# A change to a kernel

A Trainium2 kernel in raw Bass. Each change is traced through the code before it is run; then its result is given, and at the end why.

## The inputs

From the reference program:

~~~python
kernel_name = 'mk_perceiver_d2_seqx_r2_e4c3b0'
~~~

The reference program's inputs, by name, type and shape:

~~~text
x: float32 [1, 512, 512]
ctx_1024: float32 [1, 8192, 512]
mask_BxS2_bk0: bool [1, 8192]
mask_Bx1xSxS2_ik1: int32 [1, 1, 512, 8192]
L0_xattn_Wq: float32 [512, 512]
L0_xattn_bq: float32 [512]
L0_xattn_Wkv: float32 [1024, 512]
L0_xattn_bkv: float32 [1024]
L0_xattn_qn_w: float32 [32]
L0_xattn_qn_b: float32 [32]
L0_xattn_kn_w: float32 [32]
L0_xattn_kn_b: float32 [32]
L0_xattn_Wo: float32 [512, 512]
L0_xattn_bo: float32 [512]
L0_attn_w_qkv: float32 [512, 1536]
L0_attn_b_qkv: float32 [1536]
L0_attn_w_out: float32 [512, 512]
L0_attn_b_out: float32 [512]
L0_ffn_router: float32 [512, 8]
L0_ffn_W1: float32 [8, 512, 2048]
L0_ffn_W2: float32 [8, 2048, 512]
L1_xattn_Wq: float32 [512, 512]
L1_xattn_bq: float32 [512]
L1_xattn_Wk: float32 [512, 512]
L1_xattn_bk: float32 [512]
L1_xattn_Wv: float32 [512, 512]
L1_xattn_bv: float32 [512]
L1_xattn_Wo: float32 [512, 512]
L1_xattn_bo: float32 [512]
L1_attn_cantor_coords: float32 [1024]
L1_attn_Wq: float32 [512, 512]
L1_attn_Wk: float32 [512, 512]
L1_attn_Wv: float32 [512, 512]
L1_attn_Wo: float32 [512, 512]
L1_attn_bo: float32 [512]
L1_ffn_Wg: float32 [512, 8]
L1_ffn_W1: float32 [8, 512, 1024]
L1_ffn_W2: float32 [8, 1024, 512]
~~~

## The kernel

This version passes the check below. Parts that the changes do not touch are left out, as marked.

~~~python
from contextlib import ExitStack
import numpy as np
import concourse.bass as bass
from concourse import mybir
F32 = mybir.dt.float32
BF16 = mybir.dt.bfloat16
I32 = mybir.dt.int32
U8 = mybir.dt.uint8
ALU = mybir.AluOpType
ACT = mybir.ActivationFunctionType
AX = mybir.AxisListType
P = 128
D = 512
T = 512
NQ = T // P
DC = D // P
H = 16
HD = D // H
G = P // HD
S2 = 8192
KB = 512
NB = S2 // KB
KT_ = KB // P
E = 8
NR = 15
SCALE = float(HD) ** -0.5
NEG = -1.0e30
# ... lines 28 to 33 left out
C_N0, C_L0, C_N1, C_L1, C_NR, C_E, C_M = 0, 1, 32, 33, 64, 65, 81
def consts():
# ... lines 36 to 44 stand in the diff
         "chunk_cols": np.tile(p[None, :] // HD == p[None, :] % HD // (HD // DC), (P, 1)) * 1.0,
         "head_cols": (p[:, None] // HD == p[None, :] % G) / HD,
# ... lines 47 to 53 stand in the diff
    count = np.zeros((T, T))
    for off in range(-WINDOW, WINDOW):
        np.add.at(count, (i, np.clip(i + off, 0, T - 1)), 1.0)
    window = np.where(count > 0, np.log(np.maximum(count, 1.0)), NEG)
# ... lines 58 to 62 left out
def in_parts(a):
    bf = mybir.dt.np(BF16)
    parts = []
    for _ in range(3):
        parts.append(a.astype(bf))
        a = a - parts[-1].astype(np.float32)
# ... lines 69 to 81 stand in the diff
                            for q in range(NQ)]
            self.queries_of = [(max(0, P * k - WINDOW) if fixed else 0, min(T, P * k + P + WINDOW) if fixed else P * k + P)
                               for k in range(KT_)]
        self.order = list(range(KT_))[::-1] if fixed == 0 else list(range(KT_))
        self.bq, self.bk, self.bv = [f"{name}_b{x}" if name != "L1a" else "zero" for x in "qkv"]
# ... lines 87 to 93 left out
def wait_alone(eng, sem, value):
    eng.wait_ge(sem, value)
    eng.sem_inc(UNWAITED[0], 1)
# ... lines 97 to 100 left out
    for j, sem in enumerate(fresh):
# ... lines 102 to 122 left out
def active_blocks(nc, m, tag, count):
    weights_loaded = m.sem(tag + "_wk")
    steps_done, products_done, loaded = m.sem(tag + "_dve"), m.sem(tag + "_pe"), m.sem(tag + "_loaded")
    F, POS, LST = m.small[0:NB, 80:81], m.small[0:NB, 82:83], m.small[0:NB, 84:84 + NB]
    with nc.Block() as block:
# ... lines 128 to 160 left out
        def _(pe):
# ... lines 162 to 164 left out
            t.matmul(m.bank[2][0:NB, 0:1], m.upto[0:NB, 0:NB], F, start=True, stop=True).then_inc(products_done, 1)
            pe.wait_ge(steps_done, 9)
            t.matmul(m.bank[3][0:1, 0:1], m.ones[0:NB, 0:1], F, start=True, stop=True)
            t.matmul(m.bank[3][0:1, 1:1 + NB], m.index[0:NB, 0:1], LST, start=True, stop=True).then_inc(products_done, 1)
def unmasked_blocks(nc, m, tag, unmasked, count):
# ... lines 170 to 176 stand in the diff
            v.tensor_reduce(RF, unmasked, AX.X, ALU.max).then_inc(steps_done, 1)
            dve.wait_ge(steps_done, 1)
            v.tensor_scalar(m.RA[:, :], RF, 0.0, None, ALU.is_gt).then_inc(steps_done, 1)
            v.tensor_scalar(RF, RF, 0.0, None, ALU.is_le).then_inc(steps_done, 1)
            v.tensor_scalar(unmasked, unmasked, 0.0, None, ALU.is_gt).then_inc(steps_done, 1)
            dve.wait_ge(products_done, 1)
            v.tensor_reduce(F, m.bank[0][0:NB, 0:5], AX.X, ALU.add).then_inc(steps_done, 1)
            v.tensor_copy(m.RAROW[:, :], m.bank[1][:, :]).then_inc(steps_done, 1)
            dve.wait_ge(steps_done, 6)
            v.tensor_scalar(m.RN[:, :], m.RA[:, :], NEG, None, ALU.mult).then_inc(steps_done, 1)
            v.tensor_scalar(m.RNROW[:, :], m.RAROW[:, :], NEG, None, ALU.mult).then_inc(steps_done, 1)
            dve.wait_ge(steps_done, 8)
            v.tensor_scalar(F, F, 0.0, None, ALU.is_gt).then_inc(steps_done, 1)
            dve.wait_ge(products_done, 2)
            v.tensor_copy(POS, m.bank[2][0:NB, 0:1]).then_inc(steps_done, 1)
            dve.wait_ge(steps_done, 10)
            v.tensor_scalar(LST, m.ramp[0:NB, 1:NB + 1], POS, F, ALU.is_equal, ALU.mult).then_inc(steps_done, 1)
            dve.wait_ge(products_done, 3)
            v.tensor_copy(m.CTL[0:1, count:count + 1 + NB], m.bank[3][0:1, 0:1 + NB]).then_inc(steps_done, 1)
            dve.wait_ge(steps_done, 12)
        @staticmethod
        def tensor(pe):
            t = nc.tensor
            pe.wait_ge(steps_done, 4)
            for q in range(NQ):
                t.matmul(m.bank[0][0:NB, 0:1], unmasked[:, q, :], m.ones[:, 0:1], start=q == 0, stop=q == NQ - 1)
            for q in range(NQ):
                t.matmul(m.bank[0][0:NB, 1 + q:2 + q], m.ones[:, 0:NB], RF[:, q:q + 1], start=False, stop=True,
                         skip_group_check=True)
            for q in range(NQ):
                last = t.matmul(m.bank[1][:, q * P:(q + 1) * P], m.RA[:, q:q + 1].to_broadcast([P, P]), m.ident[:, :],
                                start=True, stop=True)
            last.then_inc(products_done, 1)
            pe.wait_ge(steps_done, 9)
            t.matmul(m.bank[2][0:NB, 0:1], m.upto[0:NB, 0:NB], F, start=True, stop=True).then_inc(products_done, 1)
            pe.wait_ge(steps_done, 11)
            t.matmul(m.bank[3][0:1, 0:1], m.ones[0:NB, 0:1], F, start=True, stop=True)
            t.matmul(m.bank[3][0:1, 1:1 + NB], m.index[0:NB, 0:1], LST, start=True, stop=True).then_inc(products_done, 1)
    return Parts
def normalised_rows(nc, m, tag):
    steps_done, std_ready, transposed, copied = m.sem(tag + "_ln"), m.sem(tag + "_ln_sqrt"), m.sem(tag + "_ln_tr"), m.sem(tag + "_ln_xnt")
# ... lines 218 to 221 left out
        def vector(dve):
            v = nc.vector
            for t in range(NQ):
                v.bn_stats(ST[:, 6 * t:6 * t + 6], m.X[:, t, :]).then_inc(steps_done, 1)
            dve.wait_ge(steps_done, 4)
            for t in range(NQ):
                v.bn_aggr(MV[:, 2 * t:2 * t + 2], ST[:, 6 * t:6 * t + 6]).then_inc(steps_done, 1)
            dve.wait_ge(steps_done, 8)
            v.tensor_scalar(SD, MV.rearrange("p (t k) -> p t k", k=2)[:, :, 1], 1e-5, None, ALU.add).then_inc(steps_done, 1)
            dve.wait_ge(std_ready, 1)
            v.reciprocal(SD, SD).then_inc(steps_done, 1)
            dve.wait_ge(steps_done, 10)
            for t in range(NQ):
                v.tensor_scalar(m.XN[:, t, :], m.X[:, t, :], MV[:, 2 * t:2 * t + 1], SD[:, t:t + 1],
                                ALU.subtract, ALU.mult).then_inc(steps_done, 1)
# ... lines 237 to 252 left out
        def tensor(pe):
            pe.wait_ge(steps_done, 14)
            for c in range(DC):
                for t in range(NQ):
                    last = nc.tensor.transpose(m.bank[c][:, t * P:(t + 1) * P], m.XN[:, t, c * P:(c + 1) * P], m.ident[:, :])
                last.then_inc(transposed, 1)
    return Parts
def centre(dve, v, W, MW, steps_done, k):
    Wg = W[:, :, :].rearrange("p c (h f) -> p (c h) f", f=HD)
    v.tensor_reduce(MW, Wg, AX.X, ALU.add).then_inc(steps_done, 1)
    dve.wait_ge(steps_done, k + 1)
    v.tensor_scalar(MW, MW, 1.0 / HD, None, ALU.mult).then_inc(steps_done, 1)
    dve.wait_ge(steps_done, k + 2)
    v.tensor_tensor(Wg, Wg, MW.unsqueeze(2).to_broadcast([P, DC * H, HD]), ALU.subtract).then_inc(steps_done, 1)
    return k + 3
def rows(g, n=HD):
    return slice(HD * g, HD * g + n)
def row_maxima(nc, m, L):
# ... lines 271 to 276 stand in the diff
    steps_done, centred = m.sem(n + "_dve"), m.sem(n + "_centred")
# ... lines 278 to 291 left out
    count_loaded, counted = [m.sem(f"{n}_count_mask{u}") for u in range(4)], m.sem(n + "_counted")
# ... lines 293 to 310 left out
    B = raised(nc, m, dyn, {context_loaded: 16, k_projected: DC, k_read: DC, keys_final: DC} if begun else {})
# ... lines 312 to 319 left out
    def block_of(eng, j):
        at = slice(L.count + 1 + j, L.count + 2 + j) if isinstance(j, int) else bass.ds(j + (L.count + 1), 1)
        return bass.ds(eng.value_load(m.CTL[0:1, at], min_val=0, max_val=NB - 1), 1)
    with nc.Block() as block:
# ... lines 324 to 395 left out
        def _(pe):
# ... lines 397 to 497 left out
                    project_queries(c, d)
# ... lines 499 to 504 stand in the diff
            if norm:
                for j, b in enumerate((L.bq, L.bk)):
                    last = t.matmul(m.bank[5][:, 4 * j:4 * j + 4], m.gmean[:, :], m.vec(b), start=True, stop=True)
# ... lines 508 to 556 left out
        def _(act):
            nb = blocks_to_do(act, m, L)
            a = nc.scalar
            def count(i, u):
# ... lines 561 to 704 left out
        def _(dve):
# ... lines 706 to 711 left out
            def scale(before, at):
                for half in range(2):
                    dve.wait_ge(scores_ready, before + 2 * at + half + 1)
                    s = m.KW[:, 2 * half:2 * half + 2, :]
                    v.tensor_tensor(s, s, m.pair[(2 * at + half) % 3], ALU.mult).then_inc(scores_taken, 1)
            def maxima(i, ahead):
                if dyn:
                    dve.wait_ge(scores_taken, first_pair(i))
                    dve.wait_ge(mask_loaded, i * 16 + 16 + B)
                    if L.row_mask:
                        dve.wait_ge(mask_summed, i * NQ + B)
# ... lines 723 to 729 stand in the diff
                    dve.wait_ge(mask_loaded, 16)
                for at, k in enumerate(order if ahead else range(NS)):
# ... lines 732 to 760 left out
            if norm:
                v.memset(m.EPS[:, :], 1e-6).then_inc(steps_done, 1)
                for b in ("qn_w", "qn_b"):
                    v.tensor_scalar(m.vec(b), m.vec(b), SCALE, None, ALU.mult).then_inc(steps_done, 1)
# ... lines 765 to 767 left out
            elif not dyn:
                v.tensor_scalar(m.vec(L.bq), m.vec(L.bq), SCALE, None, ALU.mult).then_inc(steps_done, 1)
            else:
# ... lines 771 to 776 stand in the diff
            if norm:
# ... lines 778 to 813 left out
def shifts(nc, m, L):
    n = L.name
    steps_done, transposed, cleared, shifts_written = (m.sem(n + x) for x in ("_shift_dve", "_shift_tr", "_shift_zero", "_shift_copied"))
    R, PART = m.small[:, 0:64], m.MXB
    parts = m.NMX.rearrange("p (a w) -> p a w", w=HD)
    class Parts:
# ... lines 820 to 828 left out
        def vector(dve):
            v = nc.vector
            v.tensor_scalar(R, m.MX[:, :], -1.0, None, ALU.mult).then_inc(steps_done, 1)
            dve.wait_ge(cleared, 2)
            k = 1
            for j in range(3):
                dve.wait_ge(steps_done, k)
                v.tensor_copy(PART[:, :], R).then_inc(steps_done, 1)
                dve.wait_ge(steps_done, k + 1)
                v.tensor_copy(parts[:, :, j], PART[:, :]).then_inc(steps_done, 1)
                v.tensor_tensor(R, R, PART[:, :], ALU.subtract).then_inc(steps_done, 1)
                k += 3
            if L.row_mask:
                F = m.small[0:1, 64:64 + NB]
                dve.wait_ge(transposed, 1)
                v.tensor_reduce(F, m.bank[4][0:1, 0:NQ * NB].rearrange("p (t b) -> p b t", b=NB), AX.X, ALU.add).then_inc(steps_done, 1)
                dve.wait_ge(steps_done, 11)
                v.tensor_scalar(m.CTL[0:1, C_M:C_M + NB], F, 0.0, None, ALU.is_lt).then_inc(steps_done, 1)
            for c in (0, 2):
                dve.wait_ge(transposed, c + 1 + L.row_mask)
                v.tensor_copy(m.SHIFT[:, c, :], m.bank[c]).then_inc(shifts_written, 1)
# ... lines 850 to 855 left out
        def tensor(pe):
            if L.row_mask:
                nc.tensor.matmul(m.bank[4][0:1, 0:NQ * NB], m.ones[:, 0:1], m.SUMS[:, :, :], start=True, stop=True).then_inc(transposed, 1)
            pe.wait_ge(steps_done, 10)
            for c in range(DC):
                for q in range(NQ):
                    at = (q * DC + c) * P
# ... lines 863 to 874 stand in the diff
    class Parts:
        @staticmethod
        def load_output_weights(sp):
            sp.dma_start(WO[:, :, :], m.d[L.wo].rearrange("(c p) n -> p c n", p=P)).then_inc(m.wo_loaded, 16)
            sp.dma_start(m.RAROWS[:, :], m.d["bo"][L.bo]).then_inc(m.wo_loaded, 16)
        @staticmethod
        def tensor(pe, sum_taken, sums, added_up, additions):
# ... lines 882 to 889 left out
            for half in HALVES:
                pe.wait_ge(inverted, 1 + (half is HALVES[1]))
# ... lines 892 to 896 left out
            def project(q, c):
                return t.matmul(m.bank[OUT[q]], m.OACC[:, c, q * P:(q + 1) * P], WO[:, c, :], start=c == 0, stop=c == DC - 1)
            def turn(q):
                pe.wait_ge(steps_done, STEPS * q + STEPS)
# ... lines 901 to 907 stand in the diff
                project(q, 0)
            for q in range(NQ):
                for c in range(1, DC):
                    if q == 0:
# ... lines 912 to 920 stand in the diff
            for q in range(NQ):
                nc.gpsimd.tensor_tensor(m.X[:, q, :], m.X[:, q, :], m.RAROWS[:, :], ALU.add).then_inc(x_added, 1)
# ... lines 923 to 941 left out
        def vector(dve):
            v = nc.vector
            dve.wait_ge(denominators, 1)
            for half in HALVES:
                v.reciprocal(INV[:, half], m.bank[0][:, half]).then_inc(inverted, 1)
            for c in range(DC):
                dve.wait_ge(spread, DC + c + 1)
                v.tensor_tensor(m.OACC[:, c, :], m.OACC[:, c, :], m.bank[SPREAD[c]], ALU.mult).then_inc(normalised, 1)
            dve.wait_ge(x_added, NQ)
            for q in range(NQ):
                dve.wait_ge(output_ready, q + 1)
                v.tensor_tensor(m.X[:, q, :], m.X[:, q, :], m.bank[OUT[q]], ALU.add).then_inc(x_added, 1)
                dve.wait_ge(x_added, NQ + q + 1)
                v.bn_stats(ST[:, 6 * q:6 * q + 6], m.X[:, q, :]).then_inc(steps_done, 1)
                dve.wait_ge(steps_done, STEPS * q + 1)
                v.bn_aggr(MV[:, 2 * q:2 * q + 2], ST[:, 6 * q:6 * q + 6]).then_inc(steps_done, 1)
                dve.wait_ge(steps_done, STEPS * q + 2)
                v.tensor_scalar(SD[:, q:q + 1], MV[:, 2 * q + 1:2 * q + 2], 1e-5, None, ALU.add).then_inc(steps_done, 1)
                dve.wait_ge(std_ready, q + 1)
                v.reciprocal(SD[:, q:q + 1], SD[:, q:q + 1]).then_inc(steps_done, 1)
                dve.wait_ge(steps_done, STEPS * q + 4)
# ... lines 963 to 968 stand in the diff
    slots_cleared, next_loaded = m.sem(L.name + "_slots"), m.sem(L.name + "_next")
# ... lines 970 to 974 left out
    steps = [(c, k) for c in range(DC) for k in range(KT_)]
    NS = len(steps)
    dyn = L.fixed is None
    kt = L.order
    whole = dyn and not L.row_mask
# ... lines 980 to 986 stand in the diff
        @block.sync
        def _(sp):
            nb = blocks_to_do(sp, m, L)
            def load_mask(j):
                b = sp.value_load(m.CTL[0:1, (bass.ds(j + (L.count + 1), 1) if not isinstance(j, int) else slice(j + L.count + 1, j + L.count + 2))],
                                  min_val=0, max_val=NB - 1)
                if L.row_mask:
                    sp.dma_start(m.MI[:, :, :], m.d["mask_k"][bass.ds(b, 1)].rearrange("a p t k -> (a p) t k")).then_inc(mask_loaded, 16)
                else:
                    sp.dma_start(m.KMW[:, :], m.d["keymask"][bass.ds(b, 1)].to_broadcast([P, KB // 4])).then_inc(mask_loaded, 16)
# ... lines 997 to 1025 left out
        def _(pe):
            nb = blocks_to_do(pe, m, L)
            t = nc.tensor
            def times_values(i, s):
# ... lines 1030 to 1034 left out
                for g in range(G):
                    h = G * c + g
                    last = t.matmul(m.bank[6 + c % 2][rows(g), q0:q1], m.V[:, kt[k], HD * h:HD * h + HD],
                                    m.PE_[:, s % NP, g, q0:q1], start=k == 0, stop=k == KT_ - 1,
                                    skip_group_check=not dyn)
                last.then_inc(product_done, 1)
            def scores(i, s, masked):
# ... lines 1042 to 1047 left out
                ks = slice(kt[k] * P, (kt[k] + 1) * P)
# ... lines 1049 to 1128 left out
        def _(dve):
            nb = blocks_to_do(dve, m, L)
            v = nc.vector
            def bias(i, kb):
                dve.wait_ge(mask_loaded, i * 16 + 16 + B)
                if L.row_mask:
                    v.scalar_tensor_tensor(m.MBK[:, kb, :], m.MI[:, kb, :], 1.0, m.RNROW[:, :],
# ... lines 1136 to 1142 stand in the diff
                    dve.wait_ge(product_done, i * NS + KT_ * c + KT_ + BP)
                    if dyn:
                        dve.wait_ge(added_up, i * DC + c + BA)
                        v.tensor_tensor(m.OACC[:, c, :], m.OACC[:, c, :], m.bank[6 + c % 2], ALU.add).then_inc(added_up, 1)
# ... lines 1147 to 1172 left out
def attention(nc, m, L, weights):
    row_maxima(nc, m, L)
    weighted_values(nc, m, L, weights)
def mixture(nc, m, tag, w1, w2, F, RS, probs, relu2, following=None):
    NF = F // KB
    XTRA = RS - P
# ... lines 1179 to 1185 stand in the diff
    activated, hidden_copied, extra_ready, extra_copied = (m.sem(tag + x) for x in ("_sigmoid", "_act", "_extra", "_extra_in"))
    extra_summed, output_copied, extra_output_copied = (m.sem(tag + x) for x in ("_folded", "_yout", "_yextra"))
    output_stored, extra_stored = m.sem(tag + "_ystored"), m.sem(tag + "_xstored")
    B = raised(nc, m, True)
    x_added = m.sem(tag + "_xadd")
    s = m.small
    LG = s[:, 0:32]
    ONE = [s[:, 32:64], s[:, 64:96]]
    T1, T2 = s[:, 96:128], s[:, 128:160]
    MM = [s[:, 160:164], s[:, 164:168]]
    IX, AA, BB = s[:, 168:172], s[:, 172:176], s[:, 176:180]
    SM = s[:, 180:212]
    NE, RD, CU = s[0:E, 212:213], s[0:E, 213:214], s[0:E, 214:215]
    LE = s[0:E, 216:232]
    RK = s[:, 232:264]
    def r3(x):
        return x.rearrange("p (t e) -> p t e", e=E)
    def bc(x):
        return x.unsqueeze(2).to_broadcast([P, NQ, E])
    ramp8 = m.ramp[:, 0:E].unsqueeze(1).to_broadcast([P, NQ, E])
# ... lines 1206 to 1209 left out
    ROWS, ROWSX = m.CT[:, 0, :], m.CT[0:XTRA, 1, :]
    XE = m.KF[:, :, :].rearrange("p c n -> p (c n)")[:, 0:DC * RS].rearrange("p (c n) -> p c n", n=RS)
    EX = m.V[:, :, :].rearrange("p c n -> p (c n)")[:, 0:8 * RS].rearrange("p (a b n) -> p a b n", a=2, b=2)
# ... lines 1213 to 1218 stand in the diff
    slots = (NR + 1) * RS
    XS, YS = (t[0:slots, :].rearrange("(r s) d -> r s d", s=RS) for t in (m.XS, m.YS))
    with nc.Block() as block:
        @block.vector
        def _(dve):
            v = nc.vector
            m.steps = 0
            def do(ins):
# ... lines 1227 to 1234 stand in the diff
                m.mark["exp"] = m.steps
                dve.wait_ge(exp_ready, 1)
                do(v.tensor_reduce(AA, r3(LG), AX.X, ALU.add))
# ... lines 1238 to 1240 left out
            for k in range(2):
# ... lines 1242 to 1247 left out
                if k == 0:
                    do(v.scalar_tensor_tensor(T1, ONE[0], LOWEST, LG, ALU.mult, ALU.add))
            do(v.tensor_tensor(SM, ONE[0], ONE[1], ALU.add))
            m.mark["selected"] = m.steps
# ... lines 1252 to 1271 stand in the diff
            for k in range(2):
                do(v.tensor_tensor(T2, RK, ONE[k], ALU.mult))
# ... lines 1274 to 1283 stand in the diff
                do(v.tensor_scalar(AA, AA, 1e-8, None, ALU.add))
                do(v.reciprocal(BB, AA))
                do(v.tensor_tensor(GW[:, :, 0], MM[0], BB, ALU.mult))
                do(v.tensor_tensor(GW[:, :, 1], MM[1], BB, ALU.mult))
            else:
                dve.wait_ge(exp_ready, 1)
                do(v.tensor_scalar(BB, AA, 1.0, None, ALU.add))
# ... lines 1291 to 1301 stand in the diff
                        out = HS[:, 4 * k:4 * k + 4, :].rearrange("p (a b) n -> p a (b n)", a=2)
                        ex = EX[:, k % 2]
                        if relu2:
# ... lines 1305 to 1307 left out
                            v.tensor_tensor(out, ex, ex, ALU.mult).then_inc(hidden_copied, 1)
                        else:
                            dve.wait_ge(activated, i * NF + k + 1 + B)
                            v.tensor_tensor(out, ex, hidden[k % 2], ALU.mult).then_inc(hidden_copied, 1)
# ... lines 1312 to 1319 left out
            for q in range(NQ):
                for k in range(2):
# ... lines 1322 to 1325 left out
                    v.scalar_tensor_tensor(m.X[:, q, :], GY[:, j, :], m.GW[:, j:j + 1], m.X[:, q, :],
                                           ALU.mult, ALU.add).then_inc(x_added, 1)
            dve.wait_ge(x_added, 2 * NQ)
        @block.sync
        def _(sp):
            def load_w1(e, k):
# ... lines 1332 to 1359 stand in the diff
                            wait_alone(sp, hidden_ready[k], i + 1 + B)
                            load_w1(e, k)
# ... lines 1362 to 1368 stand in the diff
            for q in range(NQ):
                for k in range(2):
                    j = 2 * q + k
                    nc.gpsimd.indirect_dma_start(m.XS[:, :], bass.IndirectOffsetOnAxis(ap=m.GSI[:, j:j + 1], axis=0),
                                                 m.XN[:, q, :], None).then_inc(scattered, 16)
            pool.wait_ge(steps_done, m.mark["listed"])
            nr = pool.value_load(m.CTL[0:1, C_NR:C_NR + 1], min_val=0, max_val=NR)
            if XTRA:
                wait_alone(pool, extra_stored, nr * 16 + B)
            wait_alone(pool, output_stored, nr * 16 + B)
            for q in range(NQ):
                for k in range(2):
                    j = 2 * q + k
                    nc.gpsimd.indirect_dma_start(GY[:, j, :], None, m.YS[:, :],
                                                 bass.IndirectOffsetOnAxis(ap=m.GSI[:, j:j + 1], axis=0)).then_inc(gathered[j], 16)
            pool.wait_ge(gathered[2 * NQ - 1], 16)
        @block.scalar
        def _(act):
            act.wait_ge(steps_done, m.mark["exp"])
            if probs:
# ... lines 1389 to 1395 stand in the diff
                    if not relu2:
                        for k in range(NF):
# ... lines 1398 to 1403 stand in the diff
                    wait_alone(act, output_copied, i + 1 + B)
                    act.dma_start(YS[bass.ds(i, 1), 0:P, :].rearrange("a s d -> (a s) d"), Y).then_inc(output_stored, 16)
                    if XTRA:
                        wait_alone(act, extra_output_copied, i + 1 + B)
                        act.dma_start(YS[bass.ds(i, 1), P:RS, :].rearrange("a s d -> (a s) d"), YX).then_inc(extra_stored, 16)
            if following:
                act.wait_ge(tokens_copied, nr + 1 + B)
                for c in range(DC):
                    act.wait_ge(next_keys, c + 1)
                    nc.scalar.activation(m.KF[:, c, :], m.bank[c], ACT.Identity,
                                         bias=m.vec(following.bk)[:, c:c + 1]).then_inc(next_copied, 1)
                act.wait_ge(next_copied, DC)
# ... lines 1416 to 1453 stand in the diff
                    for k in range(NF):
                        pe.wait_ge(w1_loaded[k], i * 16 + 16 + B)
                        pe.wait_ge(hidden_copied, i * NF + max(0, k - 1) + B)
                        for f in range(4):
                            out = hidden[k % 2][:, f // 2, (f % 2) * RS:(f % 2) * RS + RS]
# ... lines 1459 to 1465 stand in the diff
                    for k in range(NF):
# ... lines 1467 to 1487 left out
def build(nc, d, out):
    with ExitStack() as ctx:
        m = Chip()
        m.d = d
        m.mark = {}
# ... lines 1493 to 1495 left out
        def sem(name):
            m.open_sems.append(nc.alloc_semaphore(name=name))
            m.fresh.append(m.open_sems[-1])
            return m.open_sems[-1]
# ... lines 1500 to 1503 left out
        m.sem = sem
        m.X, m.XN, m.XNT = sb("X", [P, NQ, D]), sb("XN", [P, NQ, D]), sb("XNT", [P, DC, T])
# ... lines 1506 to 1508 left out
        m.ACC = sb("ACC", [P, 2, DC, T])
# ... lines 1510 to 1518 left out
        m.KEYROW = m.BIG[:, rest + 3 * KB:rest + 3 * KB + KB // 2].bitcast(BF16)
# ... lines 1520 to 1531 left out
        m.CON, m.VT = sb("CON", [P, len(CONST), P]), sb("VT", [P, len(VEC), 4])
        m.IDB, m.ONEB, m.PICK = (sb(x, [P, P], BF16) for x in ("IDB", "ONEB", "PICK"))
        m.KMW, m.KBIAS = sb("KM", [P, KB // 4], I32), sb("KBIAS", [P, KT_])
        m.KM = m.KMW[:, :].bitcast(U8)
        m.MX, m.MXB, m.MXW = sb("MX", [P, H * NQ]), sb("MXB", [P, H * NQ], BF16), sb("MXW", [P, H * NQ])
        m.RA, m.RN, m.WR = sb("RA", [P, NQ]), sb("RN", [P, NQ]), sb("WR", [P, DC, E])
        m.GS, m.GW, m.GSI = sb("GS", [P, 2 * NQ]), sb("GW", [P, 2 * NQ]), sb("GSI", [P, 2 * NQ], I32)
        m.UNMASKED = m.SUMS = sb("UNMASKED", [P, NQ, NB])
        m.WARM = sb("WARM", [1, 1])
# ... lines 1541 to 1549 stand in the diff
        m.pair = [banks[:, 2 * i:2 * i + 2, :] for i in range(3)]
        m.KSAVE = nc.dram_tensor("k_saved", (NB + 1, P, DC, KB), F32, kind="Internal").ap()
        m.VSAVE = nc.dram_tensor("v_saved", (NB + 1, P, KT_, D), F32, kind="Internal").ap()
        m.XS, m.YS = (nc.dram_tensor(x, ((NR + 1) * (P + HD), D), F32, kind="Internal").ap() for x in ("x_slots", "y_slots"))
        UNWAITED[:] = [nc.alloc_semaphore(name="unwaited")]
        active_blocks(nc, m, "blocks0", C_N0)
        layer_done()
# ... lines 1557 to 1563 stand in the diff
        layer_done()
        attention(nc, m, L1x, ((m.WK, "L1a_wk"), (m.WQ, "L1a_wq")))
# ... lines 1566 to 1621 left out
~~~

## The check

Each version is built for the chip and then run in the instruction-level simulator with its race detector on. The run must end, and the outputs must be finite and agree with the reference within bounds. A version can fail by a data race, a semaphore race, a deadlock, NaN or inf, wrong values, a read of memory that it has not written, or a refusal by the build. The simulator fills memory that was never written with NaN and refuses most reads of bytes that still belong to an earlier tile. The race detector takes semaphore waits and drains, with what follows from them, as order. Queue order serves between TensorE's matmuls and transposes, except in the row-tile case below; on another engine it does not order a compute instruction's write after an earlier compute instruction's read, whatever the distance. It also counts as data races, when nothing orders them, two engines on one PSUM bank and 32-partition quadrant, reads included; two matmuls from different row tiles of one tiling mode into one bank and quadrant; and two Pool instructions in which different Q7 cores both read or both write the same 16 partitions, the cores being counted from each operand's start partition. A wait on an engine's compute instruction covers its earlier compute instructions. Most reads of SBUF or PSUM bytes last written under another tensor's name are refused, padding included.

## Change 1, to the kernel above

~~~diff
--- before.py
+++ after.py
@@ -36,9 +36,10 @@
     p = np.arange(P)
     pick = (p % HD == 3) * 1.0
     rows = np.zeros((P, P))
-    rows[:, 0], rows[:, 1] = -NEG * pick, np.where(pick > 0, NEG, 1.0)
+    rows[:, 0:HD] = P + p[None, :HD]
     rows[:, HD:2 * HD] = p[:, None] % HD == p[None, :HD]
     rows[:, 2 * HD], rows[:, 2 * HD + 1] = p, pick
+    rows[:, 2 * HD + 2], rows[:, 2 * HD + 3] = -NEG * pick, np.where(pick > 0, NEG, 1.0)
     c = {"ident": np.eye(P), "group_mean": (p[:, None] // HD == p[None, :] // HD) / HD,
          "before": (p[:, None] < p[None, :]) * 1.0, "upto": (p[:, None] <= p[None, :]) * 1.0,
          "ones": np.ones((P, P)), "ramp": np.tile(p[None, :], (P, 1)) * 1.0,
@@ -47,7 +48,7 @@
          "head_rows": (p[:, None] % HD == p[None, :] // HD) * 1.0,
          "chunk_rows": (p[:, None] % HD == p[None, :] // HD * (HD // DC)) * 1.0, "rows": rows}
     return np.concatenate([c[k] for k in CONST], axis=1).astype(np.float32)
-CONST = ["ident", "group_mean", "before", "upto", "ones", "ramp", "chunk_cols", "head_cols", "head_rows", "chunk_rows", "rows"]
+CONST = ["ident", "group_mean", "before", "upto", "ones", "ramp", "rows", "chunk_cols", "head_cols", "head_rows", "chunk_rows"]
 def fixed_biases():
     i = np.arange(T)
     later = np.where(i[None, :] >= i[:, None], 0.0, NEG)
@@ -69,13 +70,14 @@
     return np.stack(parts, axis=-3)
 class Attention:
     def __init__(self, name, wq, wk, wv, wo, bo, fixed=None, count=None, norm=False, row_mask=False,
-                 keys_begun=False):
+                 keys_begun=False, lists=None):
         self.name, self.wq, self.wk, self.wv, self.wo, self.bo = name, wq, wk, wv, wo, bo
         self.fixed = fixed
         self.count = count
         self.norm = norm
         self.row_mask = row_mask
         self.keys_begun = keys_begun
+        self.lists = lists
         self.keys_of, self.queries_of = [(0, KB)] * NQ, [(0, T)] * KT_
         if fixed is not None:
             self.keys_of = [(max(0, P * q - WINDOW) if fixed else P * q, min(KB, P * q + P + WINDOW) if fixed else KB)
@@ -170,7 +172,6 @@
     steps_done, products_done = m.sem(tag + "_dve"), m.sem(tag + "_pe")
     F, POS, LST, RF = m.small[0:NB, 80:81], m.small[0:NB, 82:83], m.small[0:NB, 84:84 + NB], m.small[:, 116:120]
     class Parts:
-        listed, listed_at = steps_done, 12
         @staticmethod
         def vector(dve):
             v = nc.vector
@@ -271,6 +272,7 @@
     n = L.name + "_max"
     dyn, norm = L.fixed is None, L.norm
     N = normalised_rows(nc, m, n) if dyn else None
+    U = unmasked_blocks(nc, m, n + "_blocks", m.UNMASKED[:, :, :], L.lists) if L.lists is not None else None
     whole = dyn and not L.row_mask
     counting = norm
     wq_loaded, wv_loaded = (m.sem(f"{n}_w{x}") for x in "qv")
@@ -499,6 +501,8 @@
             if not dyn:
                 all_keys(0, [0])
                 all_queries(0)
+                if U:
+                    U.tensor(pe)
                 pe.wait_ge(wv_loaded, 16)
                 scores(0, False)
                 return
@@ -723,7 +727,7 @@
                         for q in range(NQ):
                             last = v.tensor_scalar(m.MB[:, q, :], m.MI[:, q, :], 1.0, m.RN[:, q:q + 1], ALU.is_equal, ALU.mult)
                     else:
-                        last = v.tensor_scalar(m.KEYROW, m.KM[:, 0:KB], m.rows[:, 0:1], m.rows[:, 1:2], ALU.mult, ALU.add)
+                        last = v.tensor_scalar(m.KEYROW, m.KM[:, 0:KB], m.mask_factor, m.mask_offset, ALU.mult, ALU.add)
                     last.then_inc(bias_ready, 1)
                     dve.wait_ge(bias_ready, i + 1 + B)
                 else:
@@ -771,6 +775,8 @@
                 v.tensor_scalar(m.RAROWS[:, :], m.RAROW[:, :], SCALE, None, ALU.mult).then_inc(steps_done, 1)
             if not dyn:
                 dve.wait_ge(steps_done, 2)
+                if U:
+                    U.vector(dve)
                 maxima(0, False)
                 return
             N.vector(dve)
@@ -863,12 +869,12 @@
                     last = nc.tensor.transpose(m.bank[c][:, q * P:(q + 1) * P], m.NMX[:, at:at + P], m.ident[:, :])
                 last.then_inc(transposed, 1)
     return Parts
-def project_out(nc, m, L):
+def project_out(nc, m, L, router_loaded):
     n = L.name + "_out"
     denominators, inverted, spread = (m.sem(n + x) for x in ("_den", "_inv", "_spread"))
     normalised, chunk_ready, output_ready, x_added = (m.sem(n + x) for x in ("_norm", "_biased", "_proj", "_x"))
     steps_done, std_ready, transposed, copied = (m.sem(n + x) for x in ("_ln", "_ln_sqrt", "_ln_tr", "_ln_xnt"))
-    m.wo_loaded = m.sem(n + "_wo")
+    m.wo_loaded, logits_done = m.sem(n + "_wo"), m.sem(n + "_logits")
     ST, MV, SD = m.small[:, 0:24], m.small[:, 24:32], m.small[:, 32:36]
     INV, SPREAD, OUT, TURNED = m.DACC[:, 0, :], (1, 2, 3, 4), (5, 6, 7, 0), (1, 2, 3, 4)
     WO, STEPS, HALVES = m.WV, 5, (slice(0, T // 2), slice(T // 2, T))
@@ -901,7 +907,17 @@
                 for c in range(DC):
                     last = t.transpose(m.bank[TURNED[q]][:, c * P:(c + 1) * P], m.XN[:, q, c * P:(c + 1) * P], m.ident[:, :])
                 last.then_inc(transposed, 1)
+            def logits(q):
+                if router_loaded is None:
+                    return
+                pe.wait_ge(copied, q + 1)
+                for d in range(DC):
+                    last = t.matmul(m.bank[OUT[0]][:, E * q:E * q + E], m.XNT[:, d, q * P:(q + 1) * P], m.WR[:, d, :],
+                                    start=d == 0, stop=d == DC - 1)
+                last.then_inc(logits_done, 1)
             pe.wait_ge(m.wo_loaded, 32)
+            if router_loaded is not None:
+                pe.wait_ge(router_loaded, 16)
             pe.wait_ge(added_up, additions)
             pe.wait_ge(chunk_ready, 1)
             for q in range(NQ):
@@ -912,9 +928,13 @@
                         pe.wait_ge(chunk_ready, c + 1)
                     last = project(q, c)
                 last.then_inc(output_ready, 1)
+                if q > 1:
+                    logits(q - 2)
                 if q:
                     turn(q - 1)
+            logits(NQ - 2)
             turn(NQ - 1)
+            logits(NQ - 1)
         @staticmethod
         def gpsimd(pool):
             pool.wait_ge(m.wo_loaded, 32)
@@ -963,6 +983,8 @@
                 v.tensor_scalar(m.XN[:, q, :], m.X[:, q, :], MV[:, 2 * q:2 * q + 1], SD[:, q:q + 1],
                                 ALU.subtract, ALU.mult).then_inc(steps_done, 1)
             dve.wait_ge(steps_done, STEPS * NQ)
+            if router_loaded is not None:
+                dve.wait_ge(logits_done, NQ)
     return Parts
 def weighted_values(nc, m, L, weights):
     M = shifts(nc, m, L)
@@ -980,7 +1002,7 @@
     NROW = 4 if whole else 3
     B = raised(nc, m, dyn, {product_done: NP - 1, sum_taken: NP - 1, added_up: 1})
     BP, BA = (B + NP - 1, B + 1) if dyn else (0, 0)
-    O = project_out(nc, m, L)
+    O = project_out(nc, m, L, next_loaded if L.fixed is not None else None)
     def tile_free(i, s):
         return i * NS + s - NP + 1 + BP if dyn else max(0, s - NP + 1)
     with nc.Block() as block:
@@ -1136,7 +1158,7 @@
                                            ALU.is_equal, ALU.mult).then_inc(bias_ready, 1)
                 else:
                     ks = slice(kb * P, (kb + 1) * P)
-                    v.tensor_scalar(m.KEYROW[:, ks], m.KM[:, ks], m.rows[:, 0:1], m.rows[:, 1:2],
+                    v.tensor_scalar(m.KEYROW[:, ks], m.KM[:, ks], m.mask_factor, m.mask_offset,
                                     ALU.mult, ALU.add).then_inc(bias_ready, 1)
             def body(i):
                 def add_up(c):
@@ -1179,7 +1201,6 @@
     steps_done, products_done, exp_ready = (m.sem(tag + x) for x in ("_rt_dve", "_rt_pe", "_rt_act"))
     scattered, gathered = m.sem(tag + "_scattered"), [m.sem(f"{tag}_gathered{j}") for j in range(2 * NQ)]
     next_loaded, next_keys, next_copied = (m.sem(f"{tag}_next{x}") for x in ("_loaded", "_keys", "_copied"))
-    U = unmasked_blocks(nc, m, tag + "_blocks", m.UNMASKED[:, :, :], following.count) if following else None
     m.fresh = []
     w1_loaded, w2_loaded, hidden_ready, w2_used = ([m.sem(f"{tag}_{x}_{k}") for k in range(NF)] for x in ("w1", "w2", "h", "used"))
     rows_loaded, transposed, tokens_copied = (m.sem(tag + x) for x in ("_rows", "_tr", "_tokens"))
@@ -1213,6 +1234,7 @@
     HS = m.PB[:, :, :, :].rearrange("p a b n -> p (a b n)")[:, 0:4 * NF * RS].rearrange("p (a n) -> p a n", n=RS)
     Y, YX4, YX = m.PS[:, 0, :], m.PS[:, 1, :], m.PS[0:XTRA, 2, :]
     GY = m.ACC[:, :, :, :].rearrange("p a c n -> p (a c) n")
+    HOT = m.ACC[:, :, :, :].rearrange("p a c n -> p (a c n)")[:, 0:2 * NQ * RS].rearrange("p (e q n) -> p e q n", e=2, q=NQ)
     hidden = [m.pair[j][:, :, 0:2 * RS] for j in range(2)]
     tokens = m.pair[2][:, :, 0:2 * RS]
     YB, YXB = m.bank[6], m.bank[7]
@@ -1227,8 +1249,7 @@
                 m.steps += 1
                 ins.then_inc(steps_done, 1)
                 dve.wait_ge(steps_done, m.steps)
-            dve.wait_ge(products_done, 1)
-            do(v.tensor_copy(LG, m.bank[0][:, 0:32]))
+            do(v.tensor_copy(LG, m.bank[5][:, 0:32]))
             if probs:
                 do(v.tensor_reduce(AA, r3(LG), AX.X, ALU.max))
                 do(v.tensor_tensor(r3(LG), r3(LG), bc(AA), ALU.subtract))
@@ -1252,20 +1273,30 @@
             if not probs:
                 do(v.tensor_tensor(AA, MM[1], MM[0], ALU.subtract))
                 m.mark["exp"] = m.steps
-            dve.wait_ge(products_done, 2)
-            do(v.tensor_copy(NE, m.bank[2][0:E, 0:1]))
+            dve.wait_ge(products_done, 1)
+            do(v.tensor_copy(NE, m.bank[6][0:E, 0:1]))
             do(v.tensor_scalar(RD, NE, float(RS), None, ALU.is_gt))
             for k in range(2, -(-T // RS)):
                 do(v.scalar_tensor_tensor(RD, NE, float(RS * k), RD, ALU.is_gt, ALU.add))
             m.mark["rounds"] = m.steps
-            do(v.tensor_copy(RK, m.bank[1][:, 0:32]))
-            do(v.tensor_scalar(T2, RK, float(RS), None, ALU.is_ge))
-            do(v.scalar_tensor_tensor(r3(RK), ramp8, float(RS), r3(RK), ALU.mult, ALU.add))
-            dve.wait_ge(products_done, 3)
+            do(v.tensor_copy(RK, m.bank[7][:, 0:32]))
+            def one_hot(e):
+                for q in range(NQ):
+                    do(v.tensor_scalar(HOT[:, e, q, :], m.wide_ramp[:, 0:RS], RK[:, E * q + e:E * q + e + 1],
+                                       SM[:, E * q + e:E * q + e + 1], ALU.is_equal, ALU.mult))
+            one_hot(0)
+            m.mark["hot"] = m.steps
+            dve.wait_ge(products_done, 2)
+            do(v.tensor_scalar(m.CTL[0:1, C_NR:C_NR + 1], m.bank[3][0:1, 16:17], float(E), None, ALU.add))
+            m.mark["counted"] = m.steps
             do(v.tensor_scalar(CU, m.bank[3][0:E, 0:1], float(E), None, ALU.add))
             do(v.tensor_scalar(LE, m.ramp[0:E, 0:16], CU, None, ALU.is_ge))
             m.mark["of_round"] = m.steps
-            do(v.tensor_scalar(T1[:, 0:E], m.bank[4][:, 0:E], float(RS), float(RS * (E - 1)), ALU.mult, ALU.add))
+            one_hot(1)
+            m.mark["hot1"] = m.steps
+            do(v.tensor_scalar(T2, RK, float(RS), None, ALU.is_ge))
+            do(v.scalar_tensor_tensor(r3(RK), ramp8, float(RS), r3(RK), ALU.mult, ALU.add))
+            do(v.tensor_scalar(T1[:, 0:E], m.bank[3][:, E:2 * E], float(RS), float(RS * (E - 1)), ALU.mult, ALU.add))
             do(v.scalar_tensor_tensor(T1[:, 0:E], m.ramp[:, 0:E], -float(RS), T1[:, 0:E], ALU.mult, ALU.add))
             do(v.tensor_tensor(r3(T2), r3(T2), T1[:, 0:E].unsqueeze(1).to_broadcast([P, NQ, E]), ALU.mult))
             do(v.tensor_tensor(RK, RK, T2, ALU.add))
@@ -1274,10 +1305,11 @@
                 do(v.tensor_reduce(GS[:, :, k], r3(T2), AX.X, ALU.add))
             do(v.tensor_copy(m.GSI[:, :], m.GS[:, :]))
             m.mark["slots"] = m.steps
-            do(v.tensor_scalar(m.CTL[0:1, C_NR:C_NR + 1], m.bank[5][0:1, 0:1], float(E), None, ALU.add))
+            dve.wait_ge(transposed, 1 + B)
+            v.tensor_copy(XE[:, :, :].rearrange("p (a c) n -> p a (c n)", a=2), tokens).then_inc(tokens_copied, 1)
             do(v.tensor_copy(m.CTL[0:1, C_E:C_E + E], m.ramp[0:1, 0:E]))
-            dve.wait_ge(products_done, 4)
-            do(v.tensor_copy(m.CTL[0:1, C_E + E:C_E + 16], m.bank[6][0:1, E:16]))
+            dve.wait_ge(products_done, 3)
+            do(v.tensor_copy(m.CTL[0:1, C_E + E:C_E + 16], m.bank[2][0:1, E:16]))
             m.mark["listed"] = m.steps
             if probs:
                 do(v.tensor_tensor(AA, MM[0], MM[1], ALU.add))
@@ -1291,11 +1323,7 @@
                 do(v.reciprocal(BB, BB))
                 do(v.tensor_copy(GW[:, :, 0], BB))
                 do(v.tensor_tensor(GW[:, :, 1], AA, BB, ALU.mult))
-            if following:
-                U.vector(dve)
             nr = dve.value_load(m.CTL[0:1, C_NR:C_NR + 1], min_val=0, max_val=NR)
-            dve.wait_ge(transposed, 1 + B)
-            v.tensor_copy(XE[:, :, :].rearrange("p (a c) n -> p a (c n)", a=2), tokens).then_inc(tokens_copied, 1)
             with dve.Fori(0, NR) as i:
                 with dve.If(i < nr):
                     for k in range(NF):
@@ -1332,28 +1360,19 @@
                 sp.dma_start(W1[k], m.d[w1][e, k].rearrange("a p c n -> (a p) c n")).then_inc(w1_loaded[k], 16)
             def load_w2(e, k):
                 sp.dma_start(W2[k], m.d[w2][e, k].rearrange("a p c n -> (a p) c n")).then_inc(w2_loaded[k], 16)
-            def load_rows(r):
-                sp.dma_start(ROWS, XS[r, 0:P, :].rearrange("a s d -> (a s) d")).then_inc(rows_loaded, 16)
-                if XTRA:
-                    sp.dma_start(ROWSX, XS[r, P:RS, :].rearrange("a s d -> (a s) d")).then_inc(rows_loaded, 16)
             for k in range(NF):
                 load_w1(slice(0, 1), k)
             for k in range(NF):
                 load_w2(slice(0, 1), k)
-            sp.wait_ge(scattered, 2 * NQ * 16)
-            load_rows(slice(0, 1))
-            sp.wait_ge(steps_done, m.mark["listed"])
-            nr = sp.value_load(m.CTL[0:1, C_NR:C_NR + 1], min_val=0, max_val=NR)
             if following:
-                sp.wait_ge(U.listed, U.listed_at)
                 b = bass.ds(sp.value_load(m.CTL[0:1, following.count + 1:following.count + 2], min_val=0, max_val=NB - 1), 1)
                 sp.dma_start(m.XNT[:, :, :], m.d["ctx"][b].rearrange("a p c k -> (a p) c k")).then_inc(next_loaded, 16)
                 for t, src in ((m.WK, following.wk), (m.WQ, following.wq), (m.WV, following.wv)):
                     sp.dma_start(t[:, :, :], m.d[src].rearrange("(c p) n -> p c n", p=P)).then_inc(next_loaded, 16)
+            sp.wait_ge(steps_done, m.mark["listed"])
+            nr = sp.value_load(m.CTL[0:1, C_NR:C_NR + 1], min_val=0, max_val=NR)
             with sp.Fori(0, NR) as i:
                 with sp.If(i < nr):
-                    wait_alone(sp, transposed, i + 1 + B)
-                    load_rows(bass.ds(i + 1, 1))
                     with sp.If(i + 1 < nr):
                         e = bass.ds(sp.value_load(m.CTL[0:1, bass.ds(i + (C_E + 1), 1)], min_val=0, max_val=E - 1), 1)
                         for k in range(NF):
@@ -1362,7 +1381,6 @@
                         for k in range(NF):
                             wait_alone(sp, w2_used[k], i + 1 + B)
                             load_w2(e, k)
-            wait_alone(sp, rows_loaded, nr * (32 if XTRA else 16) + (32 if XTRA else 16) + B)
         @block.gpsimd
         def _(pool):
             pool.wait_ge(steps_done, m.mark["slots"])
@@ -1389,7 +1407,7 @@
                 nc.scalar.activation(LG, LG, ACT.Exp).then_inc(exp_ready, 1)
             else:
                 nc.scalar.activation(AA, AA, ACT.Exp).then_inc(exp_ready, 1)
-            act.wait_ge(steps_done, m.mark["listed"])
+            act.wait_ge(steps_done, m.mark["counted"])
             nr = act.value_load(m.CTL[0:1, C_NR:C_NR + 1], min_val=0, max_val=NR)
             with act.Fori(0, NR) as i:
                 with act.If(i < nr):
@@ -1398,6 +1416,13 @@
                             act.wait_ge(hidden_ready[k], i + 1 + B)
                             act.wait_ge(hidden_copied, i * NF + max(0, k - 1) + B)
                             nc.scalar.activation(EX[:, k % 2], hidden[k % 2], ACT.Sigmoid).then_inc(activated, 1)
+                    with act.If(i + 1 < nr):
+                        at = nc.s_assert_within(i, 0, NR - 2, skip_runtime_bounds_check_because="inside If(i + 1 < nr)")
+                        act.wait_ge(scattered, 2 * NQ * 16)
+                        wait_alone(act, transposed, i + 2 + B)
+                        act.dma_start(ROWS, XS[bass.ds(at + 2, 1), 0:P, :].rearrange("a s d -> (a s) d")).then_inc(rows_loaded, 16)
+                        if XTRA:
+                            act.dma_start(ROWSX, XS[bass.ds(at + 2, 1), P:RS, :].rearrange("a s d -> (a s) d")).then_inc(rows_loaded, 16)
                     act.wait_ge(output_stored, i * 16 + B)
                     act.wait_ge(w2_used[NF - 1], i + 1 + B)
                     nc.scalar.activation(Y, YB, ACT.Copy).then_inc(output_copied, 1)
@@ -1416,38 +1441,39 @@
         @block.tensor
         def _(pe):
             t = nc.tensor
-            for q in range(NQ):
-                for d in range(DC):
-                    last = t.matmul(m.bank[0][:, E * q:E * q + E], m.XNT[:, d, q * P:(q + 1) * P], m.WR[:, d, :],
-                                    start=d == 0, stop=d == DC - 1)
-            last.then_inc(products_done, 1)
             pe.wait_ge(steps_done, m.mark["selected"])
             for q in range(NQ):
-                last = t.matmul(m.bank[2][0:E, 0:1], r3(SM)[:, q, :], m.ones[:, 0:1], start=q == 0, stop=q == NQ - 1)
-            for q in range(NQ):
-                for b in range(q + 1):
-                    last = t.matmul(m.bank[1][:, E * q:E * q + E], (m.before if b == q else m.ones)[:, :], r3(SM)[:, b, :],
-                                    start=b == 0, stop=b == q)
+                last = t.matmul(m.bank[6][0:E, 0:1], r3(SM)[:, q, :], m.ones[:, 0:1], start=q == 0, stop=q == NQ - 1)
+            t.matmul(m.bank[7][:, 0:NQ * E], m.before[:, :], SM, start=True, stop=False, skip_group_check=True)
+            for b in range(NQ - 1):
+                last = t.matmul(m.bank[7][:, E * (b + 1):NQ * E].rearrange("p (t e) -> p t e", e=E), m.ones[:, :],
+                                r3(SM)[:, b:b + 1, :].to_broadcast([P, NQ - 1 - b, E]), start=False, stop=b == NQ - 2,
+                                skip_group_check=True)
             last.then_inc(products_done, 1)
             pe.wait_ge(steps_done, m.mark["rounds"])
             t.matmul(m.bank[3][0:E, 0:1], m.upto[0:E, 0:E], RD, start=True, stop=True)
-            t.matmul(m.bank[4][:, 0:E], RD.to_broadcast([E, P]), m.before[0:E, 0:E], start=True, stop=True)
-            t.matmul(m.bank[5][0:1, 0:1], RD, m.ones[0:E, 0:1], start=True, stop=True).then_inc(products_done, 1)
+            t.matmul(m.bank[3][:, E:2 * E], RD.to_broadcast([E, P]), m.before[0:E, 0:E], start=True, stop=True)
+            t.matmul(m.bank[3][0:1, 16:17], RD, m.ones[0:E, 0:1], start=True, stop=True).then_inc(products_done, 1)
+            def hot_rows(e):
+                for d in range(DC):
+                    out = tokens[:, d // 2, (d % 2) * RS:(d % 2) * RS + RS]
+                    for q in range(NQ):
+                        last = t.matmul(out, m.XN[:, q, d * P:(d + 1) * P], HOT[:, e, q, :], start=q == 0, stop=q == NQ - 1)
+                last.then_inc(transposed, 1)
+            pe.wait_ge(steps_done, m.mark["hot"])
+            hot_rows(0)
             pe.wait_ge(steps_done, m.mark["of_round"])
-            t.matmul(m.bank[6][0:1, 0:16], m.ones[0:E, 0:1], LE, start=True, stop=True).then_inc(products_done, 1)
+            t.matmul(m.bank[2][0:1, 0:16], m.ones[0:E, 0:1], LE, start=True, stop=True).then_inc(products_done, 1)
             def transposes(i):
-                pe.wait_ge(rows_loaded, i * (32 if XTRA else 16) + (32 if XTRA else 16) + B)
+                pe.wait_ge(rows_loaded, (i - 1) * (32 if XTRA else 16) + B)
                 for d in range(DC):
                     out = tokens[:, d // 2, (d % 2) * RS:(d % 2) * RS + RS]
                     last = t.transpose(out[:, 0:P], ROWS[:, d * P:(d + 1) * P], m.ident[:, :])
                     if XTRA:
                         last = t.transpose(out[:, P:RS], ROWSX[:, d * P:(d + 1) * P], m.ident[0:XTRA, 0:XTRA])
                 last.then_inc(transposed, 1)
-            pe.wait_ge(steps_done, m.mark["listed"])
-            if following:
-                U.tensor(pe)
+            pe.wait_ge(steps_done, m.mark["counted"])
             nr = pe.value_load(m.CTL[0:1, C_NR:C_NR + 1], min_val=0, max_val=NR)
-            transposes(0)
             with pe.Fori(0, NR) as i:
                 with pe.If(i < nr):
                     pe.wait_ge(tokens_copied, i + 1 + B)
@@ -1459,7 +1485,11 @@
                             for d in range(DC):
                                 last = t.matmul(out, W1[k][:, d, f * P:(f + 1) * P], XE[:, d, :], start=d == 0, stop=d == DC - 1)
                         last.then_inc(hidden_ready[k], 1)
-                    transposes(i + 1)
+                    with pe.If(i < 1):
+                        pe.wait_ge(steps_done, m.mark["hot1"])
+                        hot_rows(1)
+                    with pe.If(i >= 1):
+                        transposes(i + 1)
                     pe.wait_ge(output_copied, i + B)
                     if XTRA:
                         pe.wait_ge(extra_output_copied, i + B)
@@ -1541,9 +1571,12 @@
         m.EPS, m.MINUS1 = sb("EPS", [P, 1]), sb("MINUS1", [P, 1])
         m.small, m.CTL = sb("small", [P, 264]), sb("CTL", [1, C_M + NB + 1], I32)
         tiles = {k: m.CON[:, i, :] for i, k in enumerate(CONST)}
-        m.ident, m.gmean, m.before, m.upto, m.ones, m.ramp, m.chunk_cols, m.head_cols, m.head_rows, m.chunk_rows, m.rows = (
+        m.ident, m.gmean, m.before, m.upto, m.ones, m.ramp, m.rows, m.chunk_cols, m.head_cols, m.head_rows, m.chunk_rows = (
             tiles[k] for k in CONST)
+        at = CONST.index("ramp")
+        m.wide_ramp = m.CON[:, at:at + 2, :].rearrange("p k n -> p (k n)")[:, 0:P + HD]
         m.fold, m.index, m.pick = m.rows[:, HD:2 * HD], m.rows[:, 2 * HD:2 * HD + 1], m.rows[:, 2 * HD + 1:2 * HD + 2]
+        m.mask_factor, m.mask_offset = m.rows[:, 2 * HD + 2:2 * HD + 3], m.rows[:, 2 * HD + 3:2 * HD + 4]
         m.vec = lambda name: m.VT[:, VEC.index(name), :]
         banks = ctx.enter_context(nc.psum_tensor("banks", [P, 8, 512], F32))
         m.bank = [banks[:, i, :] for i in range(8)]
@@ -1557,7 +1590,7 @@
         attention(nc, m, Attention("L0x", "L0x_wq", "L0x_wk", "L0x_wv", "L0x_wo", 0, count=C_N0, norm=True),
                   ((m.WK, "L0a_wk"), (m.WQ, "L0a_wq")))
         layer_done()
-        attention(nc, m, Attention("L0a", "L0a_wq", "L0a_wk", "L0a_wv", "L0a_wo", 1, fixed=0), ((m.WR, "L0f_router"),))
+        attention(nc, m, Attention("L0a", "L0a_wq", "L0a_wk", "L0a_wv", "L0a_wo", 1, fixed=0, lists=C_N1), ((m.WR, "L0f_router"),))
         layer_done()
         L1x = Attention("L1x", "L1x_wq", "L1x_wk", "L1x_wv", "L1x_wo", 2, count=C_N1, row_mask=True, keys_begun=True)
         mixture(nc, m, "L0f", "L0f_w1", "L0f_w2", 2048, P + HD, False, False, L1x)
~~~

### Trace

1. Hunks in order.
 - consts / CONST: `rows[:, 0:HD]` becomes 128..159, the mask pair moves to columns 66 and 67, and `rows` is placed right after `ramp`.
 - Attention / `unmasked_blocks`: gains `lists`; `listed` is dropped.
 - `row_maxima`: builds U and runs `U.tensor` (banks 0-3) and `U.vector` in the fixed layer with lists.
 - Mask bias (both places): `m.mask_factor` and `m.mask_offset` replace `m.rows` columns 0 and 1.
 - `project_out`: router logits into bank 5, new semaphore `logits_done`, and a wait on `router_loaded`.
 - `mixture`, vector: LG from bank 5, counts from bank 6, ranks from bank 7, round numbers from bank 3, list from bank 2. `HOT` lies in ACC, there are marks "hot", "hot1" and "counted", and `tokens_copied` moves earlier.
 - `mixture`, sync: the row loads go. Scalar: row loads for rounds 2 and up. Tensor: `hot_rows` for rounds 0 and 1, and the "listed" wait goes.
 - `build`: `wide_ramp`, new names, `lists=C_N1`.

2. Constants. `wide_ramp` spans two adjacent CON tiles cut to 160 columns: 0..127 from `ramp`, 128..159 from `rows[:, 0:32]`. Fold stays at 32:64, index at 64, pick at 65, and the mask pair takes 66 and 67 with the old formulas. The values agree with their uses.

3. Logits in `project_out`. Does the bank 5 write meet the DVE read of output q=0? `logits(0)` is issued at q=2 after `pe.wait_ge(copied, 1)`. That follows `turn(0)`, which waited `steps_done` 5, and the DVE's read of bank 5 precedes those steps. At q=3 comes `logits(1)`, needing copied 2, with `turn(1)` issued at q=2. The tail is `logits(2)`, `turn(3)`, `logits(3)`, so no cycle arises. WR is covered by `pe.wait_ge(router_loaded, 16)`, one weight DMA for L0a. The four groups run one after another, so clearing written-bits does not disturb finished sums. The line incrementing `copied` is left out.

4. `U` in L0a's `row_maxima`. PE writes banks 0-3 between `all_queries(0)` and `scores(0, False)`. Are the projections' evacuations before it, and is the DVE read of bank 3 at step 12 before a score write into pair 1? The printed PE wait after U is only `pe.wait_ge(wv_loaded, 16)`. The waits inside `scores` and `all_keys` are left out, so this stays open and does not carry the verdict. The CTL write itself ends with `dve.wait_ge(steps_done, 12)`, in an earlier block than the SP's moved `value_load`.

5. Ranks. Bank 7 starts with `before` over all 32 columns, then adds `ones` products for b=0 into 8:32, b=1 into 16:32, b=2 into 24:32. This equals the removed per-q sums. For the count, bank 6 is a single group over q.

6. One-hot rows. RS = 160. `HOT[:, e, q, :]` is 1 where the column equals the rank and the token picked expert e; rank 160 and up matches nothing. `RK` is still the bare rank, as the `ramp8` addition now comes after `one_hot(1)`. Out is [128, 160] with K = 128, four q per group; bank 4 or 5 holds two groups in sequence. HOT takes 1280 columns of ACC, GY j = 0..2. The gathers wait for `output_stored` at `nr * 16 + B`, reached through PE work queued after `hot_rows(1)`, so the overlay is ordered.

7. Round plumbing. ACT at i=0 loads row 2 after `transposed` 2 + B, which `hot_rows(1)` supplies at i=0. `transposes(i + 1)` at i=1 waits `rows_loaded` 32 + B: one load of two DMAs. At i = nr-1 it wants (nr-1)*32, and ACT has loaded for i = 0..nr-2, which is nr-1 loads. Counts match; `at + 2` ends at 15, inside 16 slots.

8. Removed PE wait. Previously PE passed `pe.wait_ge(steps_done, m.mark["listed"])` before the expert loop. Now it waits only on "counted". Which PSUM reads by the DVE come after "counted"? Bank 3 `[0:E, 0:1]` for CU, bank 3 `[:, E:2*E]` for T1, tokens in banks 4-5, and bank 2 `[0:1, E:16]` for the list.

9. Bank 3 first. PE in round 0 does `pe.wait_ge(tokens_copied, i + 1 + B)`. The tokens copy follows the CU and T1 reads on the DVE, and a wait on it covers earlier DVE instructions. Bank 3 is closed by that line, as are the token banks.

10. Bank 2. The DVE order is: tokens copy `.then_inc(tokens_copied, 1)`, then the CTL ramp copy, then `dve.wait_ge(products_done, 3)`, then `do(v.tensor_copy(m.CTL[0:1, C_E + E:C_E + 16], m.bank[2][0:1, E:16]))`. This read stands after the increment, so `tokens_copied` says nothing about it. What does PE write there next? `hidden[1]` is `m.pair[1]`, banks 2 and 3.

11. PE trip i=0. k=0: `w1_loaded[0]`, then `hidden_copied` at 0 + B, writes banks 0-1. k=1: `pe.wait_ge(w1_loaded[1], 16 + B)`, then `pe.wait_ge(hidden_copied, i * NF + max(0, k - 1) + B)` = 0 + B, already met. Then f=0 writes `hidden[1][:, 0, 0:160]`, bank 2 columns 0..159 on all partitions. It overlaps partition 0, columns 8..15, which the DVE still has to read. Only k=2 asks `hidden_copied` 1 + B, which would put PE after the list read; that is too late.

12. Could another path order them? `products_done` 3 runs from PE to DVE, the wrong direction. "of_round" and "counted" are earlier DVE steps; "hot1" is earlier too and waited on only after the hidden matmuls. `w1_loaded[1]` comes from a DMA that SP issued at its start, before SP's "listed" wait. Nothing orders the DVE read before the PE write. The Trainium skill's PSUM page calls a TensorE write beside a VectorE read of one bank and quadrant a collision, and here even the bytes overlap. In time the sixteen k=0 matmuls probably let the read finish, but timing is not an order.

13. Forecast. Step 11 is unordered on every schedule, in the first mixture, from printed lines. Step 4 is a possible earlier conflict of the same kind. No shape, value or deadlock fault was found. The race detector should report a data race on bank 2 between the DVE's list copy and PE's k=1 hidden matmul.

Verdict before the run: it fails with a data race (chance of passing: 8 in 100).

### Result

The version failed with a data race.

~~~text
PsumBankConflict: PSUM bank conflict (core 0): DVE READ(banks) and the earlier PE WRITE(banks) both use PSUM bank 3, partitions 0-31, and nothing orders them: the earlier instruction is PE instruction #1608 and engine DVE is only synchronized with PE instructions through #1604.
Prior Instruction I-3927 :  PE Matmult out=[dt.float32@banks_set+1536:[[4096, 128], [1, 512]]] in=[dt.float32@KF_set+196608:[[2048, 32], [1, 512]], dt.float32@XN_set+196608:[[2048, 32], [1, 128]]] start_tensor_calc=True stop_tensor_calc=True tile_size=(32, 128) tile_position=(96, 0)  update:S[L0a_max_scores]++1
Current Instruction I-4126 : DVE TensorCopy wait:S[L0a_max_blocks_pe]>=3 out=[dt.int32@CTL_set+32:[[98, 1], [1, 17]]] in=[dt.float32@banks_set+1536:[[4096, 1], [1, 17]]]  update:S[L0a_max_blocks_dve]++1
~~~

## Trying a fix

Step 4 left this open. In L0a, the DVE's copy of 17 words of bank 3 into `CTL` at 32 is step 12 of `U.vector`; PE write #1608 is the row tile at (96, 0) that ends in `L0a_max_scores`. The last PE wait on the DVE in `U.tensor` is for 11, which closes banks 0 to 2 only. `products_done` orders PE before DVE, not the return, so the change's call of `U.tensor(pe)` before `scores(0, False)` exposes bank 3. PE must wait for step 12 before leaving `U.tensor`; there the semaphore is at hand. Steps 10 to 12 found the same slip in the mixture: bank 2 is read after `tokens_copied`. Putting that list read before the tokens copy makes the existing PE wait cover it and keeps the early expert loop.

~~~diff
--- before.py
+++ after.py
@@ -214,4 +214,5 @@
             t.matmul(m.bank[3][0:1, 0:1], m.ones[0:NB, 0:1], F, start=True, stop=True)
             t.matmul(m.bank[3][0:1, 1:1 + NB], m.index[0:NB, 0:1], LST, start=True, stop=True).then_inc(products_done, 1)
+            pe.wait_ge(steps_done, 12)
     return Parts
 def normalised_rows(nc, m, tag):
@@ -1306,10 +1307,10 @@
             do(v.tensor_copy(m.GSI[:, :], m.GS[:, :]))
             m.mark["slots"] = m.steps
-            dve.wait_ge(transposed, 1 + B)
-            v.tensor_copy(XE[:, :, :].rearrange("p (a c) n -> p a (c n)", a=2), tokens).then_inc(tokens_copied, 1)
             do(v.tensor_copy(m.CTL[0:1, C_E:C_E + E], m.ramp[0:1, 0:E]))
             dve.wait_ge(products_done, 3)
             do(v.tensor_copy(m.CTL[0:1, C_E + E:C_E + 16], m.bank[2][0:1, E:16]))
             m.mark["listed"] = m.steps
+            dve.wait_ge(transposed, 1 + B)
+            v.tensor_copy(XE[:, :, :].rearrange("p (a c) n -> p a (c n)", a=2), tokens).then_inc(tokens_copied, 1)
             if probs:
                 do(v.tensor_tensor(AA, MM[0], MM[1], ALU.add))
~~~

The wait for 12 puts the bank 3 read before every score. The DVE reaches 12 from PE products already queued, so no cycle arises. In the mixture, `products_done` 3 needs only "of_round", an earlier DVE step, and the list read now precedes `tokens_copied`. No count or space changes. The remaining risk is a later fault that the first stop hid, likely in left-out uses of banks or buffers; a pass is more likely than not. Chance of passing: 77 in 100.

The patched version passed the check.

The run shows a pass of the check with both hunks together; the version was not run on a chip. The bank 3 wait cures the reported fault; neither hunk was run alone. "PE must wait for step 12 before leaving `U.tensor`" is too strict: a wait after the call, ahead of the first bank 3 score, would serve. Given up are overlap of that list copy with scores on other banks, and the tokens copy's place ahead of the mixture's list read. "Keeps the early expert loop" needs a limit: PE still enters the loop after "counted", but its first matmuls there now follow the list read, through `tokens_copied`.

## Why change 1 failed

The rule, from the message and the Trainium skill's PSUM page: two engines on one bank and quadrant need an order. In the earlier passing kernel U ran in the mixture, not before these scores. On a chip the results could be wrong: the PSUM page says that it does not arbitrate and that colliding reads return wrong data; the bytes overlap too, so the list of unmasked blocks could be wrong.

The trace in hindsight. The forecast was right in its outcome, but by another cause: it rested on bank 2 in the mixture, steps 10 to 12, while the run stopped at bank 3 in L0a. Step 4 named the real pair and saw that the only printed PE wait after U is for `wv_loaded`, but left it open over left-out lines; the result settles it. Step 13 is false in "should report a data race on bank 2"; the report is on bank 3.

The failing run stopped before the bank 2 race, which stands by the printed lines of that version. The patched version reads the list before `tokens_copied` is raised. Step 7's counts hold. Step 8 leaves out that PE has also waited for "of_round", which follows "counted" and the CU read; the bank 2 argument is not changed by it.

To carry over. When a helper that uses PSUM banks is moved in front of other work on those banks, check both directions: that its readers wait for its writers, and that each of its accesses is ordered, by a wait or a chain of waits, before another engine's next access to the same bank and quadrant.
